# A change to a kernel

A Trainium2 kernel in raw Bass. Each change is traced through the code before it is run; then its result is given, and at the end why.

## The inputs

From the reference program:

~~~python
kernel_name = 'mk_gnn_ffn_d1_gnn_r8_03ea4a'
~~~

The reference program's inputs, by name, type and shape:

~~~text
x: float32 [1250, 1024]
src: int32 [20000]
dst: int32 [20000]
L0_gnn_W: float32 [1024, 1024]
L0_gnn_b: float32 [1024]
L0_ffn_router_w: float32 [8, 1024]
L0_ffn_router_b: float32 [8]
L0_ffn_w1: float32 [8, 512, 1024]
L0_ffn_b1: float32 [8, 512]
L0_ffn_w2: float32 [8, 1024, 512]
L0_ffn_b2: float32 [8, 1024]
L0_ffn_ln_w: float32 [1024]
L0_ffn_ln_b: float32 [1024]
~~~

## The kernel

This version passes the check below. Parts that the changes do not touch are left out, as marked.

~~~python
from contextlib import ExitStack
import concourse.bass as bass
from concourse import mybir
from concourse.alu_op_type import AluOpType as ALU
F32 = mybir.dt.float32
F16 = mybir.dt.float16
F8 = mybir.dt.float8e4
I32 = mybir.dt.int32
U32 = mybir.dt.uint32
ACT = mybir.ActivationFunctionType
AXX = mybir.AxisListType.X
ds = bass.ds
P = 128
N = 1250
NT = -(-N // P)
NP = NT * P
D = 1024
DK = D // P
HALF = 512
E = 20000
EP = P
ET = -(-E // EP)
BIG = 1000.0
NE = 8
FF = 512
FK = FF // P
PIECES = 8
STAGES = 4
NW = 4 * NT
WD = P // 4
WK = NT * WD
MAIN = 5
RING = 16
EXTRA = 2
ETP = ET + MAIN + EXTRA
NSTEP = -(-(ET - MAIN) // EXTRA)
SPLIT = 4096
WORD = 20
NWORD = NW // WORD
OHW = P + WK
COUNT_GROUPS = (0, 1, 2, 3), (4, 5, 6, 7), (8, 9)
NG = len(COUNT_GROUPS)
PART_1, PART_2 = (0, 1), (2,)
STEP_BLOCKS = (0, 1), (2, 3), (4,), (5,), (6,), (7,), (8,), (9,)
NORM_GROUPS = (0,), (1,), (2, 3, 4, 5), (6, 7, 8, 9)
QUARTERS = 4
AGAIN = 4
WSCALE = 256.0
EPS1 = 1e-5
EPS2 = 1e-12
CT = 3
CH = CT * P
CPE = -(-N // CH)
CAP = CPE * CH
NROW = NP + CH
MAXC = NE + 2 * N // CH + 2
EXACT16 = 2048
RANGE_CONSTS, PE_CONSTS, EDGE_CONSTS, ALL_CONSTS = 4, 7, 8, 15
LAST_GROUPS = (0, 1, 2, 3), (4, 5, 6, 7), (8, 9)
ACT_TILES = (0, 1), (4, 5), (8,)
ADDED = LAST_GROUPS[0]
WHOLE = LAST_GROUPS[1] + LAST_GROUPS[2]
BASE = 336
CPT = CAP // P
BIG_STEPS = (EXACT16 // EP - 1 - MAIN) // EXTRA + 1
assert NWORD * WORD == NW and (MAIN + (BIG_STEPS - 1) * EXTRA) * EP < EXACT16
assert CPE & (CPE - 1) == 0
FIRST = 0, 1
FIRST_CH = len(FIRST) * P
FIRST_TILES = 7
PLAN = 32
EARLY = 4
W2AT = DK * FF
WB = 2 * PIECES * D
LO = PIECES * D
class Steps:
    def __init__(self, eng, sem):
        self.eng, self.sem, self.base, self.k = eng, sem, 0, 0
    def enter(self, base):
        self.base, self.k = base, 0
    def did(self, ins):
        self.k += 1
        ins.then_inc(self.sem, 1)
    def wait(self):
        self.eng.wait_ge(self.sem, self.base + self.k)
    def link(self, ins):
        self.did(ins)
        self.wait()
def build(nc, x, src, dst, dst_rows, wst, b, router_w, router_b, b1, b2, ln_w, ln_b,
          x2_rows, cw_rows, acc_rows, slot_table, out):
    ctx = ExitStack()
    with ctx:
        def sb(name, shape, dt):
            return ctx.enter_context(nc.sbuf_tensor(name, shape, dt))
        def sem(name):
            return ctx.enter_context(nc.semaphore(name))
# ... lines 97 to 102 left out
        zeros16 = early[:, at:at + P // 2].bitcast(F16)
# ... lines 104 to 114 left out
        ones16 = sb("ones16", [P, P], F16)
# ... lines 116 to 134 left out
        ct_hi = counts[:, 0:NT * NP // 2].bitcast(F16)
        ct_lo = counts[:, NT * NP // 2:].bitcast(F8)
# ... lines 137 to 148 left out
        at += 2 * NW
        bias_row = counts[0:1, 2 * NP:2 * NP + D]
        span_row = counts[:, at:at + 4 * NW]
        steps_f = span_row[:, 3 * NW:4 * NW]
# ... lines 153 to 159 left out
        words_f = counts[:, at:at + NWORD + 1]
        assert at + NWORD + 1 <= NP
        def strip_cols(w):
            at = NT * NP // 2 + w // 4 * (NP // 4) + w % 4 * 2 * MAIN
            return counts[:, at:at + 2 * MAIN]
        work = sb("work", [P, CT * D], F32)
# ... lines 166 to 180 left out
        deg_s = sb("deg_s", [P, NT], F32)
        deg_f = sb("deg_f", [P, NT], F32)
        q_dis = sb("q_dis", [P, NT], F32)
        dis = sb("dis", [P, NT], F32)
# ... lines 185 to 247 left out
        y_lo = counts[:, at:at + FK * CH // 2].bitcast(F16)
        assert at + FK * CH // 2 <= NT * NP * 3 // 4
        y_out = [work[:, i * D:(i + 1) * D] for i in range(CT)]
        b2_row = [wbuf1[:, 2 * PIECES * D + i * 2 * D:2 * PIECES * D + (i + 1) * 2 * D].bitcast(F32) for i in range(2)]
        fin = [wbuf0[:, r * 2 * D:(r + 1) * 2 * D].bitcast(F32) if r < PIECES
               else stage[:, (r - PIECES) * D:(r - PIECES + 1) * D] for r in range(NT)]
        stats5 = oh_all[:, 0:NT * 12].rearrange("p (r s) -> p r s", s=12)
        mv5 = cw2[:, 0:2 * NT].rearrange("p (r s) -> p r s", s=2)
        sum5, minus5, square5 = [cw[:, i * NT:(i + 1) * NT] for i in range(3)]
        var5, std5, rstd5, q5 = [cw2[:, (2 + i) * NT:(3 + i) * NT] for i in range(4)]
        e_hi = [w[:, 0:PIECES * D] for w in (wbuf0, wbuf1)]
        e_lo = [w[:, PIECES * D:2 * PIECES * D] for w in (wbuf0, wbuf1)]
        onehots = wbuf1[:, 0:(RING + EXTRA) * OHW]
        at = (RING + EXTRA) * OHW
        raw_counts = [wbuf1[:, at + i * 2 * NP:at + (i + 1) * 2 * NP].bitcast(F32) for i in range(2)]
        XT_AT = 2 * (NT - 2) * D
        at += 4 * NP
        raw16 = [wbuf1[:, at + i * NP:at + (i + 1) * NP] for i in range(2)]
        assert at + 2 * NP <= XT_AT
        xt = wbuf1[:, XT_AT:]
        w_hi, w_lo = e_hi[0], e_lo[0]
        hs = wbuf1
        ps = ctx.enter_context(nc.psum_tensor("ps", [P, 8 * HALF], F32))
        def bank(i, n=1):
            return ps[:, i * HALF:(i + n) * HALF]
        count_ps = [bank(0), bank(1)]
        raw_ps = [bank(2)[:, 0:WK], bank(7)[:, 0:WK]]
        xt_ps = bank(3, 2)
        lin_ps = bank(5, 2)
        misc_ps = bank(7)
        deg_lo_ps = misc_ps[:, WK:WK + NT]
        agg_ps = [bank(0, 2), bank(2, 2)]
        x2t_ps = bank(4, 2)
        router_ps = bank(6)
        rank_ps = bank(7)
        up_ps = [ps[:, c * HALF:c * HALF + CH] for c in range(FK)]
        x4_ps = [ps[:, (4 + i) * HALF:(4 + i) * HALF + CH] for i in range(2)]
        down_ps = [bank(6), bank(7)]
        act_step5 = sem("act_step5")
        agg_done = sem("agg_done")
        b_in = sem("b_in")
        bias_hi_done = sem("bias_hi_done")
        bias_in = sem("bias_in")
        bias_lo_done = sem("bias_lo_done")
        blank = sem("blank")
        chunks_done = sem("chunks_done")
        consts_done = sem("consts_done")
        consts_in = sem("consts_in")
        count_done = sem("count_done")
        count_hi_read = sem("count_hi_read")
        cols_done = sem("cols_done")
        deg_lo_added = sem("deg_lo_added")
        deg_lo_done = sem("deg_lo_done")
        lo_read = sem("lo_read")
        lo_turned = sem("lo_turned")
        raw32_done = sem("raw32_done")
        raw_lo_done = sem("raw_lo_done")
        cw_copied = sem("cw_copied")
        cw_done = sem("cw_done")
        cw_in = sem("cw_in")
        cw_stored = sem("cw_stored")
        deg_hi_done = sem("deg_hi_done")
        deg_sqrt = sem("deg_sqrt")
        deg_summed = sem("deg_summed")
        dis_done = sem("dis_done")
        down_done = sem("down_done")
        down_read = sem("down_read")
        dst_rows_in = sem("dst_rows_in")
        dve_step = sem("dve_step")
        dve_step3 = sem("dve_step3")
        dve_step4 = sem("dve_step4")
        dve_step5 = sem("dve_step5")
        e_lo_done = sem("e_lo_done")
        edges_in = sem("edges_in")
        finished = sem("finished")
        first_done = sem("first_done")
        first_hi_done = sem("first_hi_done")
        first_lo_done = sem("first_lo_done")
        gap_done = sem("gap_done")
        gap_exp = sem("gap_exp")
        gelu_done = sem("gelu_done")
        hs_hi_done = sem("hs_hi_done")
        hs_lo_done = sem("hs_lo_done")
        ids_in = sem("ids_in")
        last_adds = sem("last_adds")
        lin_done = sem("lin_done")
        lin_read = sem("lin_read")
        lnb_in = sem("lnb_in")
        mask_done = sem("mask_done")
# ... lines 337 to 406 left out
        def settle(eng):
            eng.sem_inc(carrier, 1)
        def stored(eng, r):
            eng.wait_ge(x2_first_stored, 16 * min(r, FIRST_TILES))
            eng.wait_ge(x2_stored, 16 * r + 16 * max(r - FIRST_TILES, 0))
        def words_of(eng):
            at = 2 * NW
            words = [eng.value_load(ranges[0:1, at + h:at + h + 1], min_val=0, max_val=2 ** WORD - 1) for h in range(NWORD)]
            return words, eng.value_load(ranges[0:1, at + NWORD:at + NWORD + 1], min_val=0, max_val=1)
        def extra_steps(eng, w):
            first = eng.value_load(ranges[0:1, w:w + 1], min_val=0, max_val=ET - 1)
            steps = eng.value_load(ranges[0:1, NW + w:NW + w + 1], min_val=0, max_val=SPLIT ** 2 - 1)
            return first, steps // SPLIT, steps % SPLIT
        block = ctx.enter_context(nc.Block())
        @block.gpsimd
        def _(pool):
# ... lines 423 to 433 left out
            g.affine_select(out=tri, in_=tri, compare_op=ALU.is_gt, fill=0.0, base=0,
                            pattern=[[1, NW]], channel_multiplier=-1).then_inc(consts_done, 1)
            g.iota(iota16, [[1, WK]], base=0, channel_multiplier=0,
                   allow_small_or_imprecise_dtypes=True).then_inc(consts_done, 1)
            pool.wait_ge(blank, 5)
# ... lines 439 to 451 left out
            def columns(m):
                for w in range(4 * m, 4 * m + 4):
                    first = pool.value_load(ranges[0:1, w:w + 1], min_val=0, max_val=ET - 1)
                    g.tensor_copy(strip_cols(w).rearrange("p (h k) -> p h k", h=2),
                                  edge_cols[:].rearrange("p (h k) -> p h k", h=2)[:, :, ds(first, MAIN)]
                                  ).then_inc(cols_done, 1)
# ... lines 458 to 460 left out
            def split_lo(q, hi, lo):
                s = q % STAGES
                cs = slice(q % PIECES * D, (q % PIECES + 1) * D)
                pool.wait_ge(w_hi_done, q + 1)
                g.tensor_tensor(lo[:, cs], stage[:, s * D:(s + 1) * D], hi[:, cs], ALU.subtract).then_inc(w_lo_done, 1)
            def xs_lo(m):
                pool.wait_ge(xs_hi_done, m + 1)
                g.tensor_tensor(xs[:, D:], xn, xs[:, 0:D], ALU.subtract).then_inc(xs_done, 1)
            def add_lnb(r):
                rs = slice(r * D, (r + 1) * D)
                pool.wait_ge(xn_done, NT + r + 1)
                g.tensor_tensor(t[:, rs], t[:, rs], b_row[:], ALU.add).then_inc(x1b_done, 1)
            def gather_first(i, ids, tiles):
                g.indirect_dma_start(out=gx0[i], out_offset=None, in_=x2_rows[0:CH + tiles * P, :],
                                     in_offset=bass.IndirectOffsetOnAxis(ap=ids[:, i:i + 1].bitcast(U32), axis=0)
                                     ).then_inc(gathered[i], 16)
# ... lines 477 to 499 left out
            def gather_weights(ids):
                for i in range(CT):
                    g.indirect_dma_start(out=cw_next[:, i * NE:(i + 1) * NE], out_offset=None, in_=cw_rows,
                                         in_offset=bass.IndirectOffsetOnAxis(ap=ids[:, i:i + 1].bitcast(U32), axis=0)
                                         ).then_inc(cw_in, 16)
            def gather(rows):
                for i in range(CT):
                    g.indirect_dma_start(out=rows[i], out_offset=None, in_=x2_rows,
                                         in_offset=bass.IndirectOffsetOnAxis(ap=ids[:, i:i + 1].bitcast(U32), axis=0)
                                         ).then_inc(gathered[i], 16)
            def chunk_ids(c, into):
                no = pool.value_load(chunk_at[0:1, ds(c, 1)], min_val=0, max_val=NE * CPE - 1)
                st4.did(g.tensor_copy(into[:], slot_ids[:, ds(no * CT, CT)]))
                st4.wait()
                settle(pool)
# ... lines 515 to 587 left out
            def piece(q, splits):
                if splits:
                    sp.wait_ge(w_lo_done, q - STAGES + 1)
                s = q % STAGES
                sp.dma_start(stage[:, s * D:(s + 1) * D], wst[q // PIECES, q % PIECES]).then_inc(stage_in[s], 16)
# ... lines 593 to 664 left out
        def _(act):
            a = nc.scalar
            scaled_of = Steps(act, w_scaled)
            def split_hi(q, hi):
                s, j = q % STAGES, q % PIECES
                piece = stage[:, s * D:(s + 1) * D]
                act.wait_ge(stage_in[s], (q // STAGES) * 16 + 16)
                scaled_of.link(a.activation(piece, piece, ACT.Copy, scale=WSCALE))
                a.activation(hi[:, j * D:(j + 1) * D], piece, ACT.Copy).then_inc(w_hi_done, 1)
            def sqrt_var(r):
                act.wait_ge(var_done, len(NORM_GROUPS) + r + 1)
                a.activation(std[:, 1:2], std[:, 0:1], ACT.Sqrt).then_inc(std_done, 1)
            def weight_hi(q):
                act.wait_ge(stage_in[q % STAGES], (q // STAGES) * 16 + 16)
                a.activation(w_hi[:, q * D:(q + 1) * D], stage[:, q % STAGES * D:(q % STAGES + 1) * D], ACT.Copy,
                             scale=WSCALE).then_inc(w_hi_done, 1)
            def norm_std(n):
                cs = slice(NORM_GROUPS[n][0], NORM_GROUPS[n][-1] + 1)
                act.wait_ge(var_done, n + 1)
                a.activation(std5[:, cs], var5[:, cs], ACT.Sqrt).then_inc(std_done, 1)
            def xs_hi(m):
                act.wait_ge(xn_done, m + 1)
                if m:
                    act.wait_ge(xt_done, m)
                a.activation(xs[:, 0:D], xn, ACT.Copy).then_inc(xs_hi_done, 1)
            def raw_out(w):
                m, j = w // 4, w % 4
                raw32, hi = [r[m % 2].rearrange("p (h d) -> p h d", d=P)[:, :, j * WD:(j + 1) * WD]
                             for r in (raw_counts, raw16)]
                strip = raw_ps[w % 2].rearrange("p (h d) -> p h d", d=WD)
                act.wait_ge(raw_done, w + 1)
                with act.If(big):
                    if m >= 2:
                        act.wait_ge(raw_lo_done, m - 1)
                    a.activation(raw32, strip, ACT.Copy).then_inc(raw32_done, 1)
                a.activation(hi, strip, ACT.Copy).then_inc(raw_read, 1)
            def count_hi(m, groups):
                for g in groups:
                    his = COUNT_GROUPS[g]
                    q, at = NG * m + g, m * NP + his[0] * P
                    act.wait_ge(count_done, q + 1)
                    a.activation(ct_hi[:, at:at + len(his) * P], count_ps[q % 2][:, 0:len(his) * P], ACT.Copy
                                 ).then_inc(count_hi_read, 1)
            def xt_hi(m):
                act.wait_ge(xt_done, m + 1)
                a.activation(xt[:, m % 2 * 2 * D:m % 2 * 2 * D + D], xt_ps, ACT.Copy).then_inc(xt_hi_done, 1)
            def h_out(m, lin_ps=lin_ps):
                act.wait_ge(lin_done, m + 1)
                a.activation(t[:, m * D:(m + 1) * D], lin_ps, ACT.Copy, scale=1.0 / WSCALE).then_inc(lin_read, 1)
# ... lines 714 to 764 left out
            h_out(NT - 2)
            act.wait_ge(deg_summed, 1)
            a.activation(deg_s[:], deg_f[:], ACT.Sqrt).then_inc(deg_sqrt, 1)
            act.wait_ge(spare_in, 1 + 16 * 3 * CT)
            act.wait_ge(dis_done, 1)
            def hs_hi(m):
                a.activation(hs[:, ds(m * 2 * D, D)], t[:, ds(m * D, D)], ACT.Copy,
                             scale=dis[:, ds(m, 1)]).then_inc(hs_hi_done, 1)
            act.wait_ge(lin_read, NT - 1)
            for m in range(NT - 1):
# ... lines 775 to 793 left out
            def first_turned(j):
                act.wait_ge(first_done, j + 1)
                a.activation(x4[:, j * 2 * CH:j * 2 * CH + FIRST_CH], x4_ps[j % 2][:, 0:FIRST_CH], ACT.Copy
                             ).then_inc(first_hi_done, 1)
# ... lines 798 to 805 left out
            def turned(c, j, at=0):
                act.wait_ge(x4_done, c * DK + (j + 1))
                a.activation(x4[:, j * 2 * CH + at:(2 * j + 1) * CH], x4_ps[j % 2][:, at:], ACT.Copy
                             ).then_inc(x4_hi_done, 1)
            def piece_hi(e, j, split):
                s = j % STAGES
                act.wait_ge(stage_in[s], (e + 2) * (16 * PIECES // STAGES) + 16 * (j // STAGES + 1))
                a.activation(split[:, j * D:(j + 1) * D], stage[:, s * D:(s + 1) * D], ACT.Copy,
                             scale=WSCALE).then_inc(w_hi_done, 1)
# ... lines 815 to 838 left out
            def next_bias(e, h, c0):
                act.wait_ge(y_ready_b2, c0 + 1)
                act.dma_start(b2_row[1 - h], b2[ds(e + 1, 1), :].rearrange("o d -> (o d)").partition_broadcast(P)
                              ).then_inc(b2_in[1 - h], 16)
# ... lines 843 to 873 left out
            def sums_of(n):
                for r in ACT_TILES[n]:
                    act.wait_ge(fin_in[r], 16)
                    st5.link(a.activation(junk[0], fin[r], ACT.Copy, accum_out=sum5[:, r:r + 1]))
                    st5.link(a.activation(minus5[:, r:r + 1], sum5[:, r:r + 1], ACT.Copy, scale=-1.0 / D))
                    st5.did(a.activation(junk[1], fin[r], ACT.Square, bias=minus5[:, r:r + 1],
                                         accum_out=square5[:, r:r + 1]))
                st5.wait()
                cs = slice(ACT_TILES[n][0], ACT_TILES[n][-1] + 1)
                a.activation(square5[:, cs], square5[:, cs], ACT.Copy, scale=1.0 / D).then_inc(square5_done, 1)
# ... lines 884 to 897 left out
        def _(dve):
            v = nc.vector
            step = Steps(dve, dve_step)
            def newton(r, x, q, steps):
                steps.link(v.tensor_tensor(q, r, x, ALU.mult))
                steps.link(v.tensor_tensor(q, q, r, ALU.mult))
                steps.link(v.tensor_scalar(q, q, -0.5, 1.5, ALU.mult, ALU.add))
                return v.tensor_tensor(r, r, q, ALU.mult)
            def carry_wait(col):
                v.tensor_copy(hold[:, 0:1], col)
            def layernorm_stats(xm, eps, steps):
                steps.did(v.bn_stats(stats[:, 0:6], xm[0]))
                steps.did(v.bn_stats(stats[:, 6:12], xm[1]))
                steps.wait()
                carry_wait(stats[:, 0:1])
                steps.link(v.bn_aggr(mv[:], stats[:]))
                return v.tensor_scalar(std[:, 0:1], mv[:, 1:2], eps, None, ALU.add)
            def norm_stats(n):
                for r in NORM_GROUPS[n]:
                    for h in range(2):
                        step.did(v.bn_stats(stats5[:, r, 6 * h:6 * h + 6], t[:, r * D + h * HALF:r * D + (h + 1) * HALF]))
                step.wait()
                for r in NORM_GROUPS[n]:
                    step.did(v.bn_aggr(mv5[:, r, :], stats5[:, r, :]))
                step.wait()
                cs = slice(NORM_GROUPS[n][0], NORM_GROUPS[n][-1] + 1)
                v.tensor_scalar(var5[:, cs], mv5[:, cs, 1], EPS1, None, ALU.add).then_inc(var_done, 1)
            def norm_rstd(n):
                cs = slice(NORM_GROUPS[n][0], NORM_GROUPS[n][-1] + 1)
                dve.wait_ge(std_done, n + 1)
                step.link(v.reciprocal(rstd5[:, cs], std5[:, cs]))
                step.link(newton(rstd5[:, cs], var5[:, cs], q5[:, cs], step))
            def xn_of(m):
                v.tensor_scalar(xn, t[:, m * D:(m + 1) * D], mv5[:, m, 0:1], rstd5[:, m:m + 1],
                                ALU.subtract, ALU.mult).then_inc(xn_done, 1)
            def xs_lo(m):
                dve.wait_ge(xs_hi_done, m + 1)
                v.scalar_tensor_tensor(xs[:, D:], xn, 1.0, xs[:, 0:D], ALU.mult, ALU.subtract).then_inc(xs_done, 1)
            def weight_lo(q):
                s, cs = q % STAGES, slice(q * D, (q + 1) * D)
                dve.wait_ge(w_hi_done, q + 1)
                v.scalar_tensor_tensor(w_lo[:, cs], stage[:, s * D:(s + 1) * D], WSCALE, w_hi[:, cs],
                                       ALU.mult, ALU.subtract).then_inc(w_lo_done, 1)
            v.memset(ident[:], 0.0).then_inc(blank, 1)
            v.memset(tri, 1.0).then_inc(blank, 1)
            v.memset(ident16[:], 0.0).then_inc(blank, 1)
            v.memset(zeros16[:], 0.0).then_inc(blank, 1)
            v.memset(tri16[:], 1.0).then_inc(blank, 1)
            step.did(v.memset(pow2[0:1, 0:1], 1.0))
# ... lines 947 to 978 left out
            step.wait()
            v.engine_nop().then_inc(spans_cols, 1)
            dve.wait_ge(x0_in, 16)
            norm_stats(0)
            dve.wait_ge(spans_tr, 1)
            step.did(v.tensor_reduce(span[0:NW, 0:1], misc_ps[0:NW, 0:2 * P], AXX, ALU.max))
            step.link(v.tensor_reduce(span[0:NW, 1:2], misc_ps[0:NW, 2 * P:4 * P], AXX, ALU.max))
            step.link(v.tensor_scalar(span[0:NW, 2:3], span[0:NW, 0:1], -1.0, BIG, ALU.mult, ALU.add))
            step.did(v.tensor_scalar(span[0:NW, 3:4], span[0:NW, 2:3], ET - 1.0, None, ALU.min))
# ... lines 988 to 1005 left out
            dve.wait_ge(spans_ps, 1)
            step.link(v.tensor_copy(span_row[0:1, 0:3 * NW], misc_ps[0:1, 0:3 * NW]))
            step.did(v.tensor_copy(ranges[0:1, 0:NW], span_row[0:1, 2 * NW:3 * NW]))
            step.did(v.scalar_tensor_tensor(steps_f[0:1, :], span_row[0:1, 0:NW], SPLIT + 1.0, span_row[0:1, NW:2 * NW],
# ... lines 1010 to 1023 left out
            def onehot_pair(w, src_col, key_col, slot):
                at = slot * OHW
                v.tensor_scalar(onehots[:, at:at + P], iota16[:, 0:P], src_col, None, ALU.is_equal)
                return v.tensor_scalar(onehots[:, at + P:at + OHW], iota16, float(w * WK), key_col,
                                       ALU.add, ALU.is_equal)
            extras, big = words_of(dve)
            def window_onehots(w):
                cols = strip_cols(w)
                dve.wait_ge(cols_done, w + 1)
                for u in range(MAIN):
# ... lines 1034 to 1036 left out
                    onehot_pair(w, cols[:, u:u + 1], cols[:, MAIN + u:MAIN + u + 1], n % RING).then_inc(onehot_done, 1)
                with dve.If(extras[w // WORD] // 2 ** (w % WORD) % 2):
                    first, s0, s1 = extra_steps(dve, w)
                    with dve.Fori(s0, s1) as i:
                        k = dve.snap(first + MAIN + (i - s0) * EXTRA).with_bounds(min_val=0, max_val=ETP - EXTRA)
                        for u in range(EXTRA):
                            dve.wait_ge(extra_used, i * EXTRA + (u + 1))
                            onehot_pair(w, src_lo[:, ds(k + u, 1)], key[:, ds(k + u, 1)], RING + u).then_inc(extra_done, 1)
            def count_lo(m):
                with dve.If(big):
                    dve.wait_ge(spare_in, 1)
                    dve.wait_ge(raw_read, 4 * m + 4)
                    dve.wait_ge(raw32_done, 4 * m + 4)
                    v.tensor_tensor(raw_lo, raw_counts[m % 2], raw16[m % 2], ALU.subtract).then_inc(raw_lo_done, 1)
                    for g, his in enumerate(COUNT_GROUPS):
                        n, cs = len(his) * P, slice(m * NP + his[0] * P, m * NP + (his[-1] + 1) * P)
                        dve.wait_ge(lo_turned, NG * m + g + 1)
                        v.tensor_tensor(ct_lo[:, cs], count_ps[0][:, 0:n], zero_row[:, 0:n],
                                        ALU.subtract, saturate=False).then_inc(lo_read, 1)
            def xt_lo(m):
                at = m % 2 * 2 * D
                dve.wait_ge(xt_hi_done, m + 1)
                v.tensor_tensor(xt[:, at + D:at + 2 * D], xt_ps, xt[:, at:at + D], ALU.subtract).then_inc(xt_lo_done, 1)
# ... lines 1060 to 1084 left out
                    xn_of(m + 1)
                    norms += 1
                else:
                    xn_of(m + 1)
                    window_onehots(windows[1])
                if not m:
                    weight_lo(5)
                xs_lo(m + 1)
                if not m:
                    weight_lo(6)
                    weight_lo(7)
                window_onehots(windows[2])
                if m:
                    count_lo(blocks[0] - 1)
                window_onehots(windows[3])
                if len(blocks) == 2:
                    window_onehots(windows[4])
                    window_onehots(windows[5])
                xt_lo(m + 1)
                if len(blocks) == 2:
                    window_onehots(windows[6])
                    count_lo(blocks[0])
                    window_onehots(windows[7])
            xn_of(NT - 1)
            xs_lo(NT - 1)
            count_lo(NT - 1)
            xt_lo(NT - 1)
            dve.wait_ge(deg_hi_done, 1)
            step.link(v.tensor_copy(deg_f[:], misc_ps[:, 0:NT]))
            with dve.If(big):
                dve.wait_ge(deg_lo_done, 1)
                v.tensor_tensor(deg_f[:], deg_f[:], deg_lo_ps, ALU.add).then_inc(deg_lo_added, 1)
                dve.wait_ge(deg_lo_added, 1)
            v.engine_nop().then_inc(deg_summed, 1)
            dve.wait_ge(deg_sqrt, 1)
            step.link(v.reciprocal(dis[:], deg_s[:]))
            newton(dis[:], deg_f[:], q_dis[:], step).then_inc(dis_done, 1)
            dve.wait_ge(dis_done, 1)
            def hs_lo(m):
                dve.wait_ge(hs_hi_done, m + 1)
                v.scalar_tensor_tensor(hs[:, ds(m * 2 * D + D, D)], t[:, ds(m * D, D)], dis[:, ds(m, 1)],
                                       hs[:, ds(m * 2 * D, D)], ALU.mult, ALU.subtract).then_inc(hs_lo_done, 1)
            for m in range(NT):
                hs_lo(m)
            st3 = Steps(dve, dve_step3)
            dve.wait_ge(consts_in, 16 * 5)
            dve.wait_ge(rw_hi_done, 1)
            v.scalar_tensor_tensor(rw_lo[:], rw[:], WSCALE, rw_hi[:], ALU.mult, ALU.subtract).then_inc(rw_lo_done, 1)
            st3.link(v.tensor_scalar(first_slot[:], first_slot[:], float(P), None, ALU.mult))
            st3.link(v.tensor_copy(carry[:], first_slot[:]))
            def x2t_lo(r):
                dve.wait_ge(x2t_hi_done, r + 1)
                v.tensor_tensor(x2t[:, D:], x2t_ps, x2t[:, 0:D], ALU.subtract).then_inc(x2t_lo_done, 1)
            def add_agg(r):
                dve.wait_ge(x_again0, 16)
                if r >= AGAIN:
                    dve.wait_ge(x_again1, 16)
                for n in range(2):
                    cs = slice(r * D + n * HALF, r * D + (n + 1) * HALF)
                    dve.wait_ge(agg_done, 2 * r + n + 1)
                    st3.did(v.scalar_tensor_tensor(t[:, cs], agg_ps[r % 2][:, n * HALF:(n + 1) * HALF], dis[:, r:r + 1],
# ... lines 1146 to 1197 left out
            def first_turned(j):
                dve.wait_ge(first_hi_done, j + 1)
                v.tensor_tensor(x4[:, (2 * j + 1) * CH:(2 * j + 1) * CH + FIRST_CH], x4_ps[j % 2][:, 0:FIRST_CH],
                                x4[:, j * 2 * CH:j * 2 * CH + FIRST_CH], ALU.subtract).then_inc(first_lo_done, 1)
            for r in range(NT + 2):
# ... lines 1203 to 1210 left out
                if r == NT + 1:
                    st3.wait()
                    v.engine_nop().then_inc(gap_done, 1)
                if 2 <= r:
                    place(r - 2)
# ... lines 1216 to 1262 left out
            def turned(c, j, at=0):
                dve.wait_ge(x4_hi_done, c * DK + (j + 1))
                v.tensor_tensor(x4[:, (2 * j + 1) * CH + at:(j + 1) * 2 * CH], x4_ps[j % 2][:, at:],
                                x4[:, j * 2 * CH + at:(2 * j + 1) * CH], ALU.subtract).then_inc(x4_lo_done, 1)
            def weights_of(c):
                dve.wait_ge(cw_in, c * (16 * CT) + 16 * CT)
                v.tensor_copy(cw_chunk[:], cw_next[:]).then_inc(cw_copied, 1)
            def piece_lo(e, j, split):
                hi, lo = split
                s = j % STAGES
                dve.wait_ge(w_hi_done, e * PIECES + (2 * PIECES + j + 1))
                v.scalar_tensor_tensor(lo[:, j * D:(j + 1) * D], stage[:, s * D:(s + 1) * D], WSCALE,
                                       hi[:, j * D:(j + 1) * D], ALU.mult, ALU.subtract).then_inc(e_lo_done, 1)
# ... lines 1276 to 1353 left out
            v.tensor_copy(needs[:], needs_f[:]).then_inc(needs_done, 1)
            with dve.If(more_first):
                with dve.Fori(1, end_first) as c:
                    chunk(c, 0, 0, None)
            expert(1, 1, 0, (e_hi[0], e_lo[0]))
            with dve.Fori(1, NE // 2 - 1) as pair:
                for h in range(2):
                    expert(pair * 2 + h, h, pair, (e_hi[1 - h], e_lo[1 - h]))
# ... lines 1362 to 1364 left out
            def weigh(r):
                by_act = any(r in pair for pair in ACT_TILES)
                mean, centre = (minus5[:, r:r + 1], ALU.add) if by_act else (mv5[:, r, 0:1], ALU.subtract)
                v.scalar_tensor_tensor(fin[r], fin[r], mean, lnw_row[:], centre, ALU.mult).then_inc(weighed, 1)
            for n, tiles in enumerate(LAST_GROUPS):
                own = tiles
                if n < len(ACT_TILES):
                    own = tiles[len(ACT_TILES[n]):]
                cs = slice(own[0], own[-1] + 1)
                for r in own:
                    dve.wait_ge(fin_in[r], 16)
# ... lines 1376 to 1382 left out
                if n < len(ACT_TILES):
                    st5.did(ins)
                    cs = slice(tiles[0], own[0])
                    dve.wait_ge(square5_done, n + 1)
                    ins = v.tensor_scalar(var5[:, cs], square5[:, cs], EPS2, None, ALU.add)
                    st5.wait()
                ins.then_inc(var5_done, 1)
                cs = slice(tiles[0], tiles[-1] + 1)
                for r in tiles[:-1]:
                    weigh(r)
# ... lines 1393 to 1405 left out
        def _(pe):
# ... lines 1407 to 1409 left out
            for i, vv in enumerate((first_v, last_v)):
                for h in range(2):
                    ins = nc.tensor.transpose(misc_ps[:, (2 * i + h) * P:(2 * i + h + 1) * P], vv[:, h, :], ident[:])
            ins.then_inc(spans_tr, 1)
            pe.wait_ge(spans_n, 1)
            mm(misc_ps[0:1, 0:NW], span[0:NW, 5:6], tri[0:NW, :], start=True, stop=True)
            mm(misc_ps[0:1, NW:2 * NW], span[0:NW, 5:6], ident[0:NW, 0:NW], start=True, stop=True)
            mm(misc_ps[0:1, 2 * NW:3 * NW], span[0:NW, 3:4], ident[0:NW, 0:NW], start=True,
               stop=True).then_inc(spans_ps, 1)
            def transposed(out, rows):
                for j in range(DK):
                    for h in range(2):
                        ins = mm(out[:, j * P:(j + 1) * P], rows[:, h * D + j * P:h * D + (j + 1) * P], ident16[:],
                                 start=(h == 0), stop=(h == 1), skip_group_check=True)
                return ins
            def turn(m):
                pe.wait_ge(xs_done, m + 1)
                if m:
                    pe.wait_ge(xt_lo_done, m)
                transposed(xt_ps, xs).then_inc(xt_done, 1)
            def count_window(w):
# ... lines 1431 to 1434 left out
                for u in range(MAIN):
# ... lines 1436 to 1438 left out
                    mm(o, onehots[:, at:at + P], onehots[:, at + P:at + OHW], start=(u == 0), stop=False,
                       skip_group_check=True).then_inc(onehot_used, 1)
                with pe.If(extras[w // WORD] // 2 ** (w % WORD) % 2):
                    _, s0, s1 = extra_steps(pe, w)
                    with pe.Fori(s0, s1) as i:
                        for u in range(EXTRA):
                            at = (RING + u) * OHW
                            pe.wait_ge(extra_done, i * EXTRA + (u + 1))
                            mm(o, onehots[:, at:at + P], onehots[:, at + P:at + OHW], start=False, stop=False,
                               skip_group_check=True).then_inc(extra_used, 1)
                mm(o[:, m * WD:(m + 1) * WD], ident16[:], ident16[:, j * WD:(j + 1) * WD], start=False, stop=False,
                   skip_group_check=True)
                mm(o[:, 0:1], zeros16, zeros16[:, 0:1], start=False, stop=True, skip_group_check=True).then_inc(raw_done, 1)
            def count_turn(m, groups):
                pe.wait_ge(raw_read, 4 * m + 4)
                for g in groups:
                    his, q = COUNT_GROUPS[g], NG * m + g
                    if q >= 2:
                        pe.wait_ge(count_hi_read, q - 1)
                    for i, hi in enumerate(his):
                        ins = mm(count_ps[q % 2][:, i * P:(i + 1) * P], raw16[m % 2][:, hi * P:(hi + 1) * P], ident16[:],
                                 start=True, stop=True)
                    ins.then_inc(count_done, 1)
            def count_turn_lo(m):
                with pe.If(big):
                    pe.wait_ge(raw_lo_done, m + 1)
                    pe.wait_ge(count_hi_read, NG * (m + 1))
                    for g, his in enumerate(COUNT_GROUPS):
                        if m + g:
                            pe.wait_ge(lo_read, NG * m + g)
                        for i, hi in enumerate(his):
                            ins = mm(count_ps[0][:, i * P:(i + 1) * P], raw_lo[:, hi * P:(hi + 1) * P], ident16[:],
                                     start=True, stop=True)
                        ins.then_inc(lo_turned, 1)
                    pe.wait_ge(lo_read, NG * (m + 1))
                    for r in range(NT):
                        cs = slice(m * NP + r * P, m * NP + (r + 1) * P)
                        ins = mm(deg_lo_ps[:, r:r + 1], ct_lo[:, cs], ones16[:, 0:1], start=(m == 0), stop=(m == NT - 1),
                                 skip_group_check=True)
                    if m == NT - 1:
                        ins.then_inc(deg_lo_done, 1)
            def linear(m, quarter, out=lin_ps):
                if quarter == 0:
                    pe.wait_ge(xt_lo_done, m + 1)
                    if m and out is lin_ps:
                        pe.wait_ge(lin_read, m)
                per = 2 * DK // QUARTERS
                for part in range(quarter * per, (quarter + 1) * per):
                    n, k = part // DK, part % DK
                    if m == 0 and n == 0:
                        pe.wait_ge(w_lo_done, k + 1)
                    at = m % 2 * 2 * D + k * P
                    x_hi, x_lo = xt[:, at:at + P], xt[:, at + D:at + D + P]
                    ws = slice(k * D + n * HALF, k * D + (n + 1) * HALF)
                    o = out[:, n * HALF:(n + 1) * HALF]
                    mm(o, x_hi, w_hi[:, ws], start=(k == 0), stop=False)
                    mm(o, x_hi, w_lo[:, ws], start=False, stop=False)
                    mm(o, x_lo, w_hi[:, ws], start=False, stop=False)
                    if k == DK - 1:
                        if m == 0 and n == 0:
                            pe.wait_ge(bias_in, 16)
                        ins = mm(o, ones16[0:2, :], bias2[0:2, n * HALF:(n + 1) * HALF], start=False, stop=True)
                if quarter == QUARTERS - 1:
                    ins.then_inc(lin_done, 1)
            pe.wait_ge(ranges_done, 1)
            pe.wait_ge(consts_done, ALL_CONSTS)
            turn(0)
            extras, big = words_of(pe)
            for m, blocks in enumerate(STEP_BLOCKS):
                windows = [4 * k + j for k in blocks for j in range(4)]
# ... lines 1509 to 1514 left out
                count_window(windows[2])
                if m:
                    count_turn(blocks[0] - 1, PART_2)
                    count_turn_lo(blocks[0] - 1)
                turn(m + 1)
                if len(blocks) == 2:
                    count_window(windows[3])
                linear(m, 2)
                if len(blocks) == 2:
                    count_window(windows[4])
                    count_window(windows[5])
                    count_turn(blocks[0], PART_1)
                    count_window(windows[6])
                    count_turn(blocks[0], PART_2)
                    count_turn_lo(blocks[0])
                count_window(windows[-1])
                linear(m, 3)
            linear(NT - 2, 0)
            count_turn(NT - 1, PART_1)
            linear(NT - 2, 1)
            count_turn(NT - 1, PART_2)
            count_turn_lo(NT - 1)
            turn(NT - 1)
            pe.wait_ge(count_hi_read, NG * NT)
            for r in range(NT):
                for m in range(NT):
                    cs = slice(m * NP + r * P, m * NP + (r + 1) * P)
                    ins = mm(misc_ps[:, r:r + 1], ct_hi[:, cs], ones16[:, 0:1], start=(m == 0), stop=(m == NT - 1),
                             skip_group_check=True)
            ins.then_inc(deg_hi_done, 1)
            linear(NT - 2, 2)
            linear(NT - 2, 3)
            for quarter in range(QUARTERS):
                linear(NT - 1, quarter, xt_ps)
            def aggregate(r, n):
                o = agg_ps[r % 2][:, n * HALF:(n + 1) * HALF]
                if r >= 2:
                    pe.wait_ge(var_done, len(NORM_GROUPS) + r - 1)
                for m in range(NT):
                    cs = slice(m * NP + r * P, m * NP + (r + 1) * P)
                    at = m * 2 * D + n * HALF
                    if r == 0:
                        pe.wait_ge(hs_lo_done, m + 1)
                    mm(o, ct_hi[:, cs], hs[:, at:at + HALF], start=(m == 0), stop=False, skip_group_check=True)
                    mm(o, ct_hi[:, cs], hs[:, D + at:D + at + HALF], start=False, stop=False, skip_group_check=True)
                with pe.If(big):
                    for m in range(NT):
                        cs = slice(m * NP + r * P, m * NP + (r + 1) * P)
                        at = m * 2 * D + n * HALF
                        mm(o, ct_lo[:, cs], hs[:, at:at + HALF], start=False, stop=False, skip_group_check=True)
                mm(o[:, 0:P], zeros16[:], zeros16[:], start=False, stop=True, skip_group_check=True).then_inc(agg_done, 1)
            def turn2(r):
                pe.wait_ge(xs_done, NT + r + 1)
                pe.wait_ge(x2t_lo_done, r)
                transposed(x2t_ps, xs).then_inc(x2t_done, 1)
            def route(r):
                pe.wait_ge(x2t_lo_done, r + 1)
                pe.wait_ge(mask_done, r)
                if r == 0:
                    pe.wait_ge(rw_lo_done, 1)
                o = router_ps[:, 0:NE]
                for k in range(DK):
                    hi, lo, ws = slice(k * P, (k + 1) * P), slice(D + k * P, D + (k + 1) * P), slice(k * NE, (k + 1) * NE)
                    mm(o, x2t[:, hi], rw_hi[:, ws], start=(k == 0), stop=False)
                    mm(o, x2t[:, hi], rw_lo[:, ws], start=False, stop=False)
                    ins = mm(o, x2t[:, lo], rw_hi[:, ws], start=False, stop=(k == DK - 1))
                ins.then_inc(router_done, 1)
            def rank(r):
                pe.wait_ge(mask_done, r + 1)
                pe.wait_ge(slots_done, r)
                mm(rank_ps[:, 0:NE], tri16[:], mask[:], start=True, stop=True)
                ins = mm(rank_ps[:, NE:2 * NE], ones16[:], mask[:], start=True, stop=True)
                if r == NT - 1:
                    v = N - r * P
                    ins = mm(rank_ps[:, 2 * NE:3 * NE], ones16[0:v, :], mask[0:v, :], start=True, stop=True)
                ins.then_inc(rank_done, 1)
            def turn_first(j, tiles):
                for i in tiles:
                    if j == 0:
                        pe.wait_ge(gathered[i], 16)
                    for h in range(2):
                        ins = mm(x4_ps[j % 2][:, i * P:(i + 1) * P],
                                 gx0[i].bitcast(F16)[:, h * D + j * P:h * D + (j + 1) * P],
                                 ident16[:], start=(h == 0), stop=(h == 1), skip_group_check=True)
                return ins
            pe.wait_ge(count_hi_read, NG * NT)
# ... lines 1601 to 1615 left out
            def turn4(c, j):
                pe.wait_ge(x4_lo_done, c * DK + (j + 1))
                for i in range(CT):
                    if j == 0:
                        pe.wait_ge(gathered[i], c * 16 + 16)
                    for h in range(2):
                        at = c % 2 * (2 * CT * D) + ((2 * i + h) * D + j * P)
                        ins = mm(x4_ps[j % 2][:, i * P:(i + 1) * P], rows16[:, ds(at, P)], ident16[:],
                                 start=(h == 0), stop=(h == 1), skip_group_check=True)
                ins.then_inc(x4_done, 1)
            def up(c, w, wide=CH, first=0):
                together = 3 if first else 2
                for js in [(j,) for j in range(DK - together)] + [tuple(range(DK - together, DK))]:
# ... lines 1629 to 1632 left out
                    for f in range(FK):
                        for j in js:
                            ws = j * FF + f * P
                            x_hi, x_lo = [x4[:, at + first:at + wide] for at in (2 * j * CH, (2 * j + 1) * CH)]
                            o = up_ps[f][:, first:wide]
                            mm(o, wbufs[:, ds(w + ws, P)], x_hi, start=(j == 0), stop=False)
                            mm(o, wbufs[:, ds(w + ws, P)], x_lo, start=False, stop=False)
                            ins = mm(o, wbufs[:, ds(w + (LO + ws), P)], x_hi, start=False, stop=(j == DK - 1))
                        if js[-1] == DK - 1:
                            ins.then_inc(up_done, 1)
            def up_rest(c, w):
                pe.wait_ge(x4_lo_done, c * DK + (DK + 2))
                def step(j):
                    for f in range(FK):
                        ws, ws_lo = [ds(w + j * FF + (at + f * P), P) for at in (0, LO)]
                        x_hi, x_lo = [x4[:, ds(j * (2 * CH) + at, CH - BASE)] for at in (BASE, CH + BASE)]
                        o = up_ps[f][:, BASE:CH]
                        first = isinstance(j, int)
                        mm(o, wbufs[:, ws], x_hi, start=first, stop=False, skip_group_check=True)
                        mm(o, wbufs[:, ws], x_lo, start=False, stop=False, skip_group_check=True)
                        mm(o, wbufs[:, ws_lo], x_hi, start=False, stop=not first, skip_group_check=True)
                step(0)
                with pe.Fori(1, DK) as j:
                    step(j)
            def down(c, w, last=False):
# ... lines 1658 to 1660 left out
                for i in range(CT):
                    for n in range(2):
                        k = 2 * i + n
                        pe.wait_ge(down_read, c * (2 * CT) + (k + 1))
                        for f in range(FK):
                            if k == 0:
                                pe.wait_ge(y_lo_done, c * FK + (f + 1))
                            ys = slice(f * CH + i * P, f * CH + (i + 1) * P)
                            ws, ws_lo = [wbufs[:, ds(w + (at + W2AT + f * D + n * HALF), HALF)] for at in (0, LO)]
                            mm(down_ps[n], y_hi[:, ys], ws, start=(f == 0), stop=False)
                            mm(down_ps[n], y_hi[:, ys], ws_lo, start=False, stop=False)
# ... lines 1672 to 1675 left out
            def half_of(c):
                return pe.value_load(chunk_at[0:1, ds(c, 1)], min_val=0, max_val=NE * CPE - 1) // CPE % 2 * WB
            def weights_ready(table, c):
                need = pe.value_load(table[0:1, ds(c, 1)], min_val=FK, max_val=NE * PIECES)
                pe.wait_ge(e_lo_done, need)
                settle(pe)
# ... lines 1682 to 1714 left out
def kernel(x, src, dst, L0_gnn_W, L0_gnn_b, L0_ffn_router_w, L0_ffn_router_b, L0_ffn_w1, L0_ffn_b1, L0_ffn_w2,
# ... lines 1716 to 1723 left out
    def edge_tiles(a, behind):
        rows = np.full((ET * EP,), behind, a.dtype)
        rows[:E] = a
        return rows.reshape(ET, EP)
# ... lines 1728 to 1748 left out
    args = {k: nc.dram_tensor(k + "_in", a.shape, mybir.dt.from_np(a.dtype), kind="ExternalInput").ap()
            for k, a in arrays.items()}
    y = nc.dram_tensor("out_dram", (NP, D), F32, kind="ExternalOutput").ap()
    scratch = {
        "x2_rows": nc.dram_tensor("x2_rows", (NROW, D), F32).ap(),
        "cw_rows": nc.dram_tensor("cw_rows", (NROW, NE), F32).ap(),
        "acc_rows": nc.dram_tensor("acc_rows", (NROW, D), F32).ap(),
        "slot_table": nc.dram_tensor("slot_table", (NE * CAP, 1), I32).ap(),
# ... lines 1757 to 1761 left out
~~~

## The check

Each version is built for the chip and then run in the instruction-level simulator with its race detector on. The run must end, and the outputs must be finite and agree with the reference within bounds. A version can fail by a data race, a semaphore race, a deadlock, NaN or inf, wrong values, a read of memory that it has not written, or a refusal by the build. The simulator fills memory that was never written with NaN and refuses most reads of bytes that still belong to an earlier tile.

## Change 1, to the kernel above

~~~diff
--- before.py
+++ after.py
@@ -275,7 +275,7 @@
         xt_ps = bank(3, 2)
         lin_ps = bank(5, 2)
         misc_ps = bank(7)
-        deg_lo_ps = misc_ps[:, WK:WK + NT]
+        deg_lo_ps = misc_ps[:, 48:48 + NT]
         agg_ps = [bank(0, 2), bank(2, 2)]
         x2t_ps = bank(4, 2)
         router_ps = bank(6)
@@ -296,8 +296,6 @@
         count_done = sem("count_done")
         count_hi_read = sem("count_hi_read")
         cols_done = sem("cols_done")
-        deg_lo_added = sem("deg_lo_added")
-        deg_lo_done = sem("deg_lo_done")
         lo_read = sem("lo_read")
         lo_turned = sem("lo_turned")
         raw32_done = sem("raw32_done")
@@ -306,7 +304,7 @@
         cw_done = sem("cw_done")
         cw_in = sem("cw_in")
         cw_stored = sem("cw_stored")
-        deg_hi_done = sem("deg_hi_done")
+        deg_done = sem("deg_done")
         deg_sqrt = sem("deg_sqrt")
         deg_summed = sem("deg_summed")
         dis_done = sem("dis_done")
@@ -1109,13 +1107,9 @@
             xs_lo(NT - 1)
             count_lo(NT - 1)
             xt_lo(NT - 1)
-            dve.wait_ge(deg_hi_done, 1)
+            dve.wait_ge(deg_done, 1)
             step.link(v.tensor_copy(deg_f[:], misc_ps[:, 0:NT]))
-            with dve.If(big):
-                dve.wait_ge(deg_lo_done, 1)
-                v.tensor_tensor(deg_f[:], deg_f[:], deg_lo_ps, ALU.add).then_inc(deg_lo_added, 1)
-                dve.wait_ge(deg_lo_added, 1)
-            v.engine_nop().then_inc(deg_summed, 1)
+            v.tensor_tensor(deg_f[:], deg_f[:], deg_lo_ps, ALU.add).then_inc(deg_summed, 1)
             dve.wait_ge(deg_sqrt, 1)
             step.link(v.reciprocal(dis[:], deg_s[:]))
             newton(dis[:], deg_f[:], q_dis[:], step).then_inc(dis_done, 1)
@@ -1471,12 +1465,6 @@
                                      start=True, stop=True)
                         ins.then_inc(lo_turned, 1)
                     pe.wait_ge(lo_read, NG * (m + 1))
-                    for r in range(NT):
-                        cs = slice(m * NP + r * P, m * NP + (r + 1) * P)
-                        ins = mm(deg_lo_ps[:, r:r + 1], ct_lo[:, cs], ones16[:, 0:1], start=(m == 0), stop=(m == NT - 1),
-                                 skip_group_check=True)
-                    if m == NT - 1:
-                        ins.then_inc(deg_lo_done, 1)
             def linear(m, quarter, out=lin_ps):
                 if quarter == 0:
                     pe.wait_ge(xt_lo_done, m + 1)
@@ -1539,9 +1527,16 @@
             for r in range(NT):
                 for m in range(NT):
                     cs = slice(m * NP + r * P, m * NP + (r + 1) * P)
-                    ins = mm(misc_ps[:, r:r + 1], ct_hi[:, cs], ones16[:, 0:1], start=(m == 0), stop=(m == NT - 1),
-                             skip_group_check=True)
-            ins.then_inc(deg_hi_done, 1)
+                    mm(misc_ps[:, r:r + 1], ct_hi[:, cs], ones16[:, 0:1], start=(m == 0), stop=(m == NT - 1),
+                       skip_group_check=True)
+            mm(deg_lo_ps, zeros16[:], zeros16[:, 0:NT], start=True, stop=False, skip_group_check=True)
+            with pe.If(big):
+                for r in range(NT):
+                    for m in range(NT):
+                        cs = slice(m * NP + r * P, m * NP + (r + 1) * P)
+                        mm(deg_lo_ps[:, r:r + 1], ct_lo[:, cs], ones16[:, 0:1], start=False, stop=False,
+                           skip_group_check=True)
+            mm(deg_lo_ps, zeros16[:], zeros16[:, 0:NT], start=False, stop=True, skip_group_check=True).then_inc(deg_done, 1)
             linear(NT - 2, 2)
             linear(NT - 2, 3)
             for quarter in range(QUARTERS):
~~~

### Trace

1. The hunks, in order.
- Hunk 1: `deg_lo_ps` moves from `misc_ps[:, WK:WK + NT]` to `misc_ps[:, 48:48 + NT]`, still in bank 7.
- Hunk 2: semaphores `deg_lo_added` and `deg_lo_done` are removed.
- Hunk 3: `deg_hi_done` is renamed `deg_done`.
- Hunk 4 (VectorE): it waits on `deg_done`. The `If(big)` block and the `engine_nop` go. The add of `deg_lo_ps` into `deg_f` is unconditional and increments `deg_summed`.
- Hunk 5 (TensorE, `count_turn_lo`): the per-block `deg_lo_ps` matmuls and their increment go.
- Hunk 6 (TensorE): the hi sums lose their increment. Added are a zero matmul with `start=True` on `deg_lo_ps`, 100 lo matmuls under `If(big)`, and a closing zero matmul that increments `deg_done`.

2. Numbers. NT = ceil(1250/128) = 10, NP = 1280, WD = 32, WK = 320, NW = 40, NG = 3. The old `deg_lo_ps` was columns 320..329 of bank 7, beyond `raw_ps[1] = bank(7)[:, 0:WK]`, columns 0..319. The new one is columns 48..57, inside `raw_ps[1]`. The hi sums use columns 0..9, also inside it.

3. Does the new write to columns 48..57 meet a reader of `raw_ps[1]`? The readers are in `raw_out(w)` on ScalarE for odd w: the `raw32` copy under `If(big)`, then the `hi` copy with `.then_inc(raw_read, 1)`. The last window is w = 39, and 39 % 2 = 1, so it lies in bank 7.
`count_turn(9, PART_1)` runs `pe.wait_ge(raw_read, 4 * m + 4)`, that is 40, ahead of the degree matmuls. All 40 `hi` copies are then complete.
The `raw32` copy increments `raw32_done`. With `big`, `count_lo(9)` waits `raw32_done >= 40` before the subtract that raises `raw_lo_done` to 10. `count_turn_lo(9)` waits `raw_lo_done >= 10`. Both readers have finished before the zero matmul issues.

4. Do VectorE's early reads of bank 7 overlap? It reads `misc_ps[0:NW, 0:2 * P]` and `misc_ps[0:1, 0:3 * NW]`, columns 0..119 in the latter, which cover 48..57. Both are tied by `step.link`, so VectorE waits for their completion before going on. Later it increments `xt_lo_done`, and `linear(NT - 2, 0)` waits `xt_lo_done >= 9` before the degree matmuls. That wait puts the new write behind the reads.

5. Does the new write race TensorE's own writes to `raw_ps[1]`? The Trainium skill, TensorE: Matmul & The Clock Gate, states that matmuls start and end in program order. Window 39's closing matmul also incremented `raw_done`, which `raw_out(39)` waited for and `raw_read >= 40` implies. The zero matmul contracts over all 128 rows, so no row tiles are in play.

6. Written-bits, without `big`. The Trainium skill, PSUM — Partial Sum Buffer, states that a first matmul clears the bits, not the data, over the whole bank on the quadrants it writes. A later one adds where the bit is set and overwrites where it is clear.
- r = 0: m = 0 clears bank 7 and writes column 0; m = 1..9 add.
- r = 5: m = 0 clears the bits of columns 0..4, whose finished sums stay as data.
- r = 9: the same, ending with column 9 complete.
- The zero matmul with `start=True` clears the bank again, leaves columns 0..9 as data, writes 0 into 48..57 on 128 partitions and sets those bits.
- The closing matmul with `start=False` adds 0.
`deg_lo_ps` holds zeros, so `deg_f + 0` equals the old result on this path. The same page warns that two groups open at once in one bank and quadrant cannot both use the first flag. Here the hi groups are closed before the lo group opens.

7. Written-bits, with `big`. Columns 48..57 hold 0 with bits set. For r = 0, m = 0..9 adds the column sums of `ct_lo[:, m*1280 : m*1280 + 128]` into column 48. For r = 9, m = 9 the slice is 12672..12799, added into column 57. `ct_lo` spans (9600 − 6400) × 4 = 12800 one-byte elements if `counts` has 9600 columns, the bound that `NT * NP * 3 // 4` gives; the allocation line is left out. The slice formula equals the one `count_lo` writes with, whose last end is 9·1280 + 1280 = 12800. No `start=True` falls between the zero matmul and the close. The sum is the full lo degree.

8. Who writes `ct_lo` before the moved reads? `count_lo(m)` writes three groups and increments `lo_read` for each. Hunk 5 keeps `pe.wait_ge(lo_read, NG * (m + 1))`. At m = 9 that is 30 = 3 × 10 writes, and it precedes the new block in TensorE's stream. Without `big`, `ct_lo` is not read at all. The only waits removed anywhere are `deg_lo_done` and `deg_lo_added`, treated in step 10.

9. Operands of the zero matmuls. `zeros16` is 64 fp32 columns bitcast to F16, 128 elements a partition. The stationary operand is [128, 128], the moving one [128, 10], and the output [128, 10] fp32 at byte 192 of bank 7, inside one bank.
Is `zeros16` still zero? It is set by `v.memset(zeros16[:], 0.0).then_inc(blank, 1)`. GpSimd waits `blank >= 5`, and TensorE waits `consts_done >= ALL_CONSTS`; which increments follow that `blank` wait is in omitted lines. Directly, VectorE increments `xt_lo_done` long after the memset, past many completion waits. TensorE reads `zeros16` both before the new use, in `count_window`, and after it, in `aggregate`, so its bytes are live across this point. The lo matmul keeps its F8 and F16 operands and changes only its flags.

10. Semaphores. `deg_done` gets one increment, on a matmul outside the `If`, on both paths. By the order in step 5 it covers the 100 hi matmuls and the lo ones. VectorE waits for 1, then copies columns 0..9.
`step.link` waits for that copy to complete, so the add's read of `deg_f` is guarded on the same engine. The add has one PSUM input and one SBUF input, and writes SBUF.
`deg_summed` now sits on the add itself, once. ScalarE's `act.wait_ge(deg_summed, 1)` precedes the Sqrt of `deg_f`. `newton` reads `deg_f` after `deg_sqrt >= 1`, which follows the add. No wait forms a cycle, since TensorE needs nothing new from VectorE.
The printed uses of the three old names all lie in the diff. Uses in omitted lines cannot be seen.

11. Does a later access to bank 7 collide with VectorE's add? After `deg_done`, TensorE writes `lin_ps` (banks 5, 6), `xt_ps` (3, 4) and `agg_ps` (0..3). The next bank 7 writer is `rank`, and `aggregate(0, n)` waits on `hs_lo_done`. VectorE raises that only after `dis_done`, which is downstream of the add. The call order of `rank` and `aggregate` is in omitted lines. `rank` itself waits `mask_done`, whose increment is also left out. ScalarE's `h_out` reads banks 5, 6 and 3, 4, not 7.

12. The change moves the lo sums out of the interleaved window phase into one zero-seeded group. No printed line shows a race, an unmet wait or a wrong sum. The riskiest new access is the `start=True` zero write into columns 48..57 of `raw_ps[1]`. It is closed by `pe.wait_ge(raw_read, 4 * m + 4)` at m = 9, and with `big` by `pe.wait_ge(raw_lo_done, m + 1)`. The unconditional read of `deg_lo_ps` is fed by that same zero matmul and ordered by `deg_done`. The version is expected to pass.

Verdict before the run: it passes the check (chance of passing: 90 in 100).

### Result

The version passed the check. It also gave the right result on a Trainium2 chip.

## Why change 1 passed

A near version failed with a data race:

~~~text
PsumBankConflict: PSUM bank conflict (core 0): DVE READ(ps) and the earlier PE WRITE(ps) both use PSUM bank 7, partitions 0-31, and nothing orders them: the earlier instruction is PE instruction #1096 and engine DVE is only synchronized with PE instructions through #1082.
Prior Instruction I-13890 :  PE Matmult out=[dt.float32@ps_set+3632:[[4096, 128], [1, 10]]] in=[dt.float16@rows_and_counts_set+320:[[25344, 128], [1, 10]], dt.float16@rows_and_counts_set+320:[[25344, 128], [1, 128]]] start_tensor_calc=False stop_tensor_calc=True tile_size=(128, 128) tile_position=(0, 0)  update:S[deg_done]++1
[cut]
~~~

From that version to this one:

~~~diff
--- before.py
+++ after.py
@@ -306,5 +306,4 @@
         cw_stored = sem("cw_stored")
         deg_done = sem("deg_done")
-        deg_hi_done = sem("deg_hi_done")
         deg_sqrt = sem("deg_sqrt")
         deg_summed = sem("deg_summed")
@@ -1109,7 +1108,6 @@
             count_lo(NT - 1)
             xt_lo(NT - 1)
-            dve.wait_ge(deg_hi_done, 1)
+            dve.wait_ge(deg_done, 1)
             step.link(v.tensor_copy(deg_f[:], misc_ps[:, 0:NT]))
-            dve.wait_ge(deg_done, 1)
             v.tensor_tensor(deg_f[:], deg_f[:], deg_lo_ps, ALU.add).then_inc(deg_summed, 1)
             dve.wait_ge(deg_sqrt, 1)
@@ -1530,15 +1528,15 @@
                 for m in range(NT):
                     cs = slice(m * NP + r * P, m * NP + (r + 1) * P)
-                    ins = mm(misc_ps[:, r:r + 1], ct_hi[:, cs], ones16[:, 0:1], start=(m == 0), stop=(m == NT - 1),
-                             skip_group_check=True)
-            ins.then_inc(deg_hi_done, 1)
-            linear(NT - 2, 2)
+                    mm(misc_ps[:, r:r + 1], ct_hi[:, cs], ones16[:, 0:1], start=(m == 0), stop=(m == NT - 1),
+                       skip_group_check=True)
             mm(deg_lo_ps, zeros16[:], zeros16[:, 0:NT], start=True, stop=False, skip_group_check=True)
             with pe.If(big):
-                with pe.Fori(0, NT) as m:
-                    for r in range(NT):
-                        mm(deg_lo_ps[:, r:r + 1], ct_lo[:, ds(m * NP + r * P, P)], ones16[:, 0:1], start=False, stop=False,
+                for r in range(NT):
+                    for m in range(NT):
+                        cs = slice(m * NP + r * P, m * NP + (r + 1) * P)
+                        mm(deg_lo_ps[:, r:r + 1], ct_lo[:, cs], ones16[:, 0:1], start=False, stop=False,
                            skip_group_check=True)
             mm(deg_lo_ps, zeros16[:], zeros16[:, 0:NT], start=False, stop=True, skip_group_check=True).then_inc(deg_done, 1)
+            linear(NT - 2, 2)
             linear(NT - 2, 3)
             for quarter in range(QUARTERS):
~~~

Both degree sums lie in PSUM bank 7, as they did before; the change moves `deg_lo_ps` to columns 48..57 and puts its matmuls, with the two zero matmuls, after the hi sums. The easiest break is VectorE's copy of `misc_ps[:, 0:NT]`, columns 0..9, running while TensorE still writes columns 48..57. The Trainium skill, PSUM — Partial Sum Buffer, gives the rule: two engines on one bank and quadrant collide even at disjoint columns.

`dve.wait_ge(deg_done, 1)` ahead of the copy keeps it right, since `deg_done` sits on the closing zero matmul, the last degree write, and matmuls complete in program order.

The near version waited only on `deg_hi_done` before the copy and on `deg_done` after it. Its message names the closing matmul: `update:S[deg_done]++1`, ten columns at `ps_set+3632`, and 7 × 512 + 48 = 3632. VectorE was synchronized only through #1082, while that write is #1096. The read is cut from the message; the copy is the only VectorE read of bank 7 between the two waits, and the add stands behind the wait on `deg_done`.

In the original kernel, with `big` the lo matmuls stood in `count_turn_lo`, ahead of the hi sums, so `deg_hi_done` covered every bank 7 write. This version also gave the right result on a chip; the near version on a chip: not run.

The trace in hindsight. Step 10 decided it: `deg_done` rides on the closing matmul outside the `If`, and VectorE waits for it before copying columns 0..9. Step 4 is loose on one call: the reduce of `misc_ps[0:NW, 0:2 * P]` is under `step.did`, and the wait in the next `step.link` covers it. The trace found that wait without stating why it matters for the copy, namely a bank conflict at disjoint columns, and step 12 ranked the write into `raw_ps[1]` as riskiest instead.

Steps 7, 9, 10 and 11 rested partly on left-out lines: the size of `counts`, the `consts_done` increments, old semaphore names, and the order of `rank`. The pass settles the names and shows no race on the path taken. Whether `big` was set is not shown, so steps 7 and 8 stand on the code alone.

To carry over. When a change adds matmuls into a PSUM bank and quadrant that another engine reads, check for each such read that the reader's wait comes before it and covers the last matmul writing there ahead of it, directly or through another engine's wait, and that matmuls meant to follow the read wait for it, even where the columns are disjoint.
